# A change to a kernel

A Trainium2 kernel in Tile. Each change is traced through the code before it is run; then its result is given, and at the end why.

## The inputs

The reference program's inputs, by name, type and shape:

~~~text
L0_attn_x: float32 [8, 512, 128]
L0_attn_W_q: float32 [128, 128]
L0_attn_b_q: float32 [128]
L0_attn_W_k: float32 [128, 128]
L0_attn_b_k: float32 [128]
L0_attn_W_v: float32 [128, 128]
L0_attn_b_v: float32 [128]
L0_attn_W_o: float32 [128, 128]
L0_attn_b_o: float32 [128]
L0_attn_rel_k_table: float32 [5, 8]
L0_attn_rel_v_table: float32 [5, 8]
L0_ffn_Wqkv: float32 [6, 128, 3072]
L0_ffn_q_scale: float32 [6, 64]
L0_ffn_k_scale: float32 [6, 64]
L0_ffn_Wo: float32 [6, 1024, 128]
L0_ffn_ln_g: float32 [6, 128]
L0_ffn_ln_b: float32 [6, 128]
L0_ffn_W1: float32 [6, 128, 682]
L0_ffn_b1: float32 [6, 682]
L0_ffn_W2: float32 [6, 341, 128]
L0_ffn_b2: float32 [6, 128]
~~~

## The kernel

This version passes the check below. Parts that the changes do not touch are left out, as marked.

~~~python
import math
from contextlib import ExitStack
import numpy as np
import concourse.bass as bass
import concourse.tile as tile
from concourse import mybir
from concourse._compat import with_exitstack
from concourse.masks import make_identity
F32 = mybir.dt.float32
F32R = mybir.dt.float32r
BF16 = mybir.dt.bfloat16
I32 = mybir.dt.int32
AF = mybir.ActivationFunctionType
ALU = mybir.AluOpType
AX = mybir.AxisListType
PSUM = bass.MemoryType.PSUM
P = 128
B, S, E = 8, 512, 128
NT = S // P
NEG = -1.0e30
AH, AD = 16, 8
VW = AH * (AD + 1) + 32 - (AD + 1)
INV = 1.0 / math.sqrt(AD)
PSA = (2, 3, 2)
LEAD = 55
LAG = 3
OFF = (-34, -19, -13, -12, -9, -1, 6, 7, 3, 3, -3, 14, 27, -23)
ENG = dict(ou="A", qs="V", ks="V", mask="P", p6=7)
EARLY = (1, 2)
EARLY_N = 17
DEPTH = 6
H, D = 16, 64
INNER = H * D
W = 32
ORDERS = (
    "p0 p1 v0 f s0 w2 + p2 f p3 q0 f f q1 s1 w2 k0 v1 w1 a0 r a1 w1 k1 v2 v3",
    "p0 s0 w2 p1 p2 v0 q0 f p3 f + f q1 s1 w2 k0 v1 w1 a0 r a1 w1 k1 v2 v3 f",
    "p0 p1 s0 w2 v0 v1 f p2 q0 q1 p3 s1 w2 k0 w1 + a0 r a1 w1 k1 v2 v3",
    "p0 p1 s0 w2 v0 f p2 q0 + q1 p3 v1 s1 w2 k0 w1 a0 r a1 w1 k1 v2 v3",
)
PSB = (2, 6)
VAR = {'Z': '', 'N': '', 'C': '0', 'D': 0, 'hl': 'P', 'xl': 'P', 'fl': 'P', 'v': 'AAAA', 'q': 'AA', 'k': 'AA', 'pr': 'P', 'R5': 0, 'lo2': 'V'}
NW = P // W
QK_SCALE = 8.0
DFF = int(E * 4 * 2 / 3)
FCH = [(c, min(P, DFF - c)) for c in range(0, DFF, P)]
LN_EPS = 1e-5
LATE = ((slice(0, E // 2), 0), (slice(E // 2, E), 1))
RSQRT = float(0x5F3759DF)
def rsqrt(nc, y, x, t, s=None):
    v = nc.vector
    v.tensor_scalar(y.bitcast(I32), x.bitcast(I32), -0.5, RSQRT, ALU.mult, ALU.add)
    v.tensor_mul(t, x, y)
    v.tensor_mul(t, t, y)
    if s is None:
        v.scalar_tensor_tensor(t, t, -10 / 3, t, ALU.add, ALU.mult)
    else:
        v.tensor_scalar_add(s, t, -10 / 3)
        v.tensor_mul(t, t, s)
    v.scalar_tensor_tensor(y, t, 5.0, y, ALU.add, ALU.mult)
    v.tensor_mul(t, x, y)
    v.scalar_tensor_tensor(t, t, -0.5 * (3 / 8) ** 3, y, ALU.mult, ALU.mult)
    v.scalar_tensor_tensor(y, t, 1.5 * (3 / 8), y, ALU.add, ALU.mult)
@with_exitstack
def kernel_body(ctx: ExitStack, tc: tile.TileContext, i: dict, out: bass.AP):
    nc = tc.nc
    const = ctx.enter_context(tc.tile_pool(name="const", bufs=1))
    state = ctx.enter_context(tc.tile_pool(name="state", bufs=1))
    ident = const.tile([P, P], F32, name="ident")
    make_identity(nc, ident)
    ident_b = const.tile([P, P], BF16, name="ident_b")
    nc.vector.tensor_copy(ident_b, ident)
    xt = state.tile([P, B, S + 1], F32, name="xt")
    nc.vector.memset(xt[:, :, 0:1], 0.0)
    spare = {}
    layers = local_layers(tc, i, ident, ident_b, xt, out, spare)
    rel_attention(tc, i, ident, ident_b, xt, out, layers, spare)
    for _ in layers:
        pass
@with_exitstack
def rel_attention(ctx: ExitStack, tc, i, ident, ident_b, xt, out, layers, spare):
    nc = tc.nc
    cp = ctx.enter_context(tc.tile_pool(name="a_const", bufs=1))
    p2 = ctx.enter_context(tc.tile_pool(name="a_p2", bufs=2))
    p6 = ctx.enter_context(tc.tile_pool(name="a_p6", bufs=ENG["p6"]))
    p9 = ctx.enter_context(tc.tile_pool(name="a_p9", bufs=9))
    ps_e = ctx.enter_context(tc.tile_pool(name="a_e", bufs=PSA[1], space=PSUM))
    ps_t = ctx.enter_context(tc.tile_pool(name="a_t", bufs=PSA[2], space=PSUM))
    ps_o = ctx.enter_context(tc.tile_pool(name="a_o", bufs=1, space=PSUM))
    spare["pool"] = ps_t
    before = ExitStack()
    bp = before.enter_context(tc.tile_pool(name="a_before", bufs=2, side="right"))
    ps_s = before.enter_context(tc.tile_pool(name="a_s", bufs=PSA[0], space=PSUM, side="right"))
    work = {}
    def rows(x, b):
        return x[b].rearrange("(t p) e -> p t e", p=P)
    def fetch(b):
        x = p2.tile([P, NT, E], F32, name="a_x", bufs=1)
        nc.sync.dma_start(out=x, in_=rows(i["x"], b))
        work[b] = {"x": x, "own": [], "v": [], "kv": [], "q": [], "mx": {}, "p": {}}
    def fetch_again(b):
        x = work[b]["x"] = p2.tile([P, NT, E], F32, name="a_res", bufs=1)
        nc.sync.dma_start(out=x, in_=rows(i["x"], b))
        nc.gpsimd.tensor_add(x, x, bias["o"].unsqueeze(1).to_broadcast([P, NT, E]))
    fetch(0)
    weights = cp.tile([P, 4 * E], F32, name="a_weights")
    nc.scalar.dma_start(out=weights, in_=i["a_weights"])
    wqkv, wo = weights[:, : 3 * E], weights[:, 3 * E :]
    given = cp.tile([P, 4 * E + 6 * AD], F32, name="a_biases")
    nc.sync.dma_start(out=given, in_=i["a_biases"].partition_broadcast(P))
    bias = {n: given[:, k * E : (k + 1) * E] for k, n in enumerate("qkvo")}
    for k, n in enumerate(("k0", "k1", "k2", "v0", "v1", "v2")):
        bias[n] = bp.tile([P, E], F32, name=f"a_bias_{n}", bufs=1)
        nc.gpsimd.tensor_add(
            bias[n].rearrange("p (h d) -> p h d", d=AD),
            bias[n[0]].rearrange("p (h d) -> p h d", d=AD),
            given[:, 4 * E + k * AD : 4 * E + (k + 1) * AD]
            .unsqueeze(1)
            .to_broadcast([P, AH, AD]),
        )
    masks = p2.tile([P, 2 * (P + 1) + 1], F32, name="a_masks", tag="a_res", bufs=1)
    nc.scalar.dma_start(out=masks, in_=i["a_masks"])
    masks_b = cp.tile([P, 2 * (P + 1)], BF16, name="a_masks_b")
    nc.gpsimd.tensor_copy(masks_b, masks[:, : 2 * (P + 1)])
    mask, maskT = masks_b[:, : P + 1], masks_b[:, P + 1 :]
    first = cp.tile([P, 1], F32, name="a_first")
    nc.gpsimd.tensor_copy(first, masks[:, 2 * (P + 1) :])
    last = (B - 1) % 3
    qz, kTs = [], []
    for n in range(3):
        pool = cp if n == last else bp
        qz.append(pool.tile([P, 4, 4, S], F32R, name=f"a_qz{n}", bufs=1))
        kTs.append(pool.tile([P, 4, S], F32R, name=f"a_kT{n}", bufs=1))
    qs, ks = [], []
    for n in range(2):
        t = bp.tile([P, AH, 32], F32, name=f"a_qs{n}", bufs=1)
        nc.gpsimd.memset(t[:, :, 3 * AD :], 0.0)
        qs.append(t)
    for n in range(2):
        t = bp.tile([P, AH, 32], F32, name=f"a_ks{n}", bufs=1)
        nc.gpsimd.memset(t[:, :, 3 * AD :], 0.0)
        nc.gpsimd.memset(t[:, :, 3 * AD : 3 * AD + 2], 1.0)
        ks.append(t)
    vs = [cp.tile([P, NT, VW], F32, name=f"a_v{n}") for n in range(2)]
    xT = bp.tile([P, S + 1], F32, name="a_xT", bufs=1)
    nc.gpsimd.memset(xT[:, 0:1], 0.0)
    zero = bp.tile([P, 1], F32, name="a_zero", bufs=1)
    nc.gpsimd.memset(zero, 0.0)
    def clear(n):
        for j in range(4):
            for g in range(4):
                if n == 1:
                    nc.scalar.copy(qz[n][:, j, g], zero.to_broadcast([P, S]))
                    continue
                engine = nc.vector if n == 0 and g % 2 else nc.gpsimd
                engine.memset(qz[n][:, j, g].bitcast(F32), 0.0)
    def clear_values():
        for v in vs:
            nc.gpsimd.memset(v, 0.0)
            nc.gpsimd.memset(v[:, :, AD : AH * (AD + 1) : AD + 1], 1.0)
    def of_head(v, t):
        return v[:, t, : AH * (AD + 1)].rearrange("p (h d) -> p h d", d=AD + 1)[:, :, 0:AD]
    def heads(t):
        return t.rearrange("p (h d) -> p h d", d=AD)
    def wide(t):
        return t.unsqueeze(2).to_broadcast([P, AH, AD])
    def twice(t):
        return heads(t).unsqueeze(2).to_broadcast([P, AH, 2, AD])
    def turn(src):
        tr = ps_t.tile([P, 4, P], F32, name="a_turn_ps", tag="t")
        for g in range(4):
            nc.tensor.transpose(
                tr[:, g, :], src[:, 4 * g : 4 * g + 4, :].rearrange("p h r -> p (h r)"), ident
            )
        return tr
    def norm(b):
        x = work[b]["x"]
        bn = bp.tile([P, NT, 6], F32, name="a_bn")
        mv = bp.tile([P, NT, 2], F32, name="a_mv")
# ... lines 180 to 182 left out
        var = bp.tile([P, NT], F32, name="a_var")
        nc.vector.tensor_scalar_add(var, mv[:, :, 1], LN_EPS)
        rstd = bp.tile([P, NT], F32, name="a_rstd")
        rsqrt(nc, rstd, var, bp.tile([P, NT], F32, name="a_rt"))
# ... lines 187 to 190 left out
    def turn_x(b):
        tr = ps_t.tile([P, NT, P], F32, name="a_xn_ps", tag="t")
        for t in range(NT):
            nc.tensor.transpose(tr[:, t, :], work[b]["x"][:, t, :], ident)
        nc.scalar.copy(xT[:, 1 : S + 1], tr.rearrange("p t q -> p (t q)"))
        for r, c in LATE:
            nc.scalar.copy(xt[r, b, c : c + S], tr[r])
    def project(b, t):
        w = work[b]
        ps = ps_t.tile([P, 3, E], F32, name="a_tok_ps", tag="t")
        nc.tensor.matmul(
            ps.rearrange("p a e -> p (a e)"),
            lhsT=xT[:, 1 + t * P : 1 + (t + 1) * P],
            rhs=wqkv,
            start=True,
            stop=True,
        )
        ps1 = ps_t.tile([P, 2, E], F32, name="a_tok1_ps", tag="t")
        nc.tensor.matmul(
            ps1.rearrange("p a e -> p (a e)"),
            lhsT=xT[:, t * P : (t + 1) * P],
            rhs=wqkv[:, E:],
            start=True,
            stop=True,
        )
        q = bp.tile([P, E], F32, name="a_q", bufs=3)
        nc.vector.tensor_add(q, ps[:, 0, :], bias["q"])
        k0 = bp.tile([P, E], F32, name="a_k0")
        nc.vector.tensor_add(k0, ps[:, 1, :], bias["k0"])
        kv = bp.tile([P, 2, E], F32, name="a_kv", bufs=4)
        nc.scalar.copy(kv, ps[:, 1:3, :])
        kv1 = bp.tile([P, 2, E], F32, name="a_kv1", bufs=4)
        nc.scalar.copy(kv1, ps1)
        w["kv"].append((kv, kv1))
        qr, kr = qs[t % 2], ks[t % 2]
        hi = qr[:, :, 0 : 2 * AD].rearrange("p h (a d) -> p h a d", a=2)
        nc.scalar.copy(hi.bitcast(F32R), twice(q))
        (nc.gpsimd if ENG["qs"]=="P" else nc.vector).tensor_sub(qr[:, :, 2 * AD : 3 * AD].bitcast(F32R), heads(q), qr[:, :, 0:AD])
        hi = kr[:, :, 0 : 4 * AD].rearrange("p h (a d) -> p h a d", a=4)[:, :, 0:3:2, :]
        nc.scalar.copy(hi.bitcast(F32R), twice(k0))
        (nc.gpsimd if ENG["ks"]=="P" else nc.vector).tensor_sub(kr[:, :, AD : 2 * AD].bitcast(F32R), heads(k0), kr[:, :, 0:AD])
        w["q"].append(q)
    def own(b, t):
        w = work[b]
        q, (kv, kv1) = w["q"][t], w["kv"][t]
        k1 = bp.tile([P, E], F32, name="a_k1", bufs=1)
        k2 = bp.tile([P, E], F32, name="a_k2", bufs=1)
        nc.gpsimd.tensor_add(k1, kv1[:, 0, :], bias["k1"])
        nc.gpsimd.tensor_add(k2, kv[:, 0, :], bias["k2"])
        s = p9.tile([P, 2, AH], F32, name="a_s")
        nc.gpsimd.tensor_mul(k1, k1, q)
        nc.gpsimd.tensor_mul(k2, k2, q)
        nc.vector.tensor_reduce(s[:, 0, :], heads(k1), AX.X, ALU.add)
        nc.vector.tensor_reduce(s[:, 1, :], heads(k2), AX.X, ALU.add)
        if t == 0:
            nc.vector.tensor_scalar_add(s[:, 0, :], s[:, 0, :], first)
        w["own"].append(s)
    def turn_q(b, t):
        q = bp.tile([P, 4, P], F32, name="a_qT", bufs=1)
        nc.scalar.copy(q.bitcast(F32R), turn(qs[t % 2]))
        for j in range(4):
            r = slice(32 * j, 32 * j + 32)
            nc.sync.dma_start(
                out=qz[b % 3][r, j, :, t * P : (t + 1) * P].bitcast(F32), in_=q[r]
            )
    def turn_k(b, t):
        w = work[b]
        if t == 0:
            w["kT"] = kTs[b % 3]
        nc.scalar.copy(w["kT"][:, :, t * P : (t + 1) * P], turn(ks[t % 2]))
    def maxima(b, t, g):
        w = work[b]
        if g == 0:
            w["mx"][t] = bp.tile([P, AH], F32, name="a_mx")
        n = (t + 1) * P
        m = {1: 4, 2: 2, 3: 1, 4: 1}[t + 1]
        first_key = max(t * P - 1, 0)
        width = n - first_key
        for j in range(0, 4, m):
            sc = ps_s.tile([P, S], F32, name="a_sc_ps")
            sc = sc[:, : m * n].rearrange("p (a k) -> p a k", a=m)
            nc.tensor.matmul(
                sc[:, :, first_key:],
                lhsT=ident_b,
                rhs=mask[:, P + 1 - width :].unsqueeze(1).to_broadcast([P, m, width]),
                start=True,
                stop=False,
                skip_group_check=True,
            )
            for a in range(m):
                nc.tensor.matmul(
                    sc[:, a, :],
                    lhsT=qz[b % 3][:, j + a, g, t * P : n],
                    rhs=w["kT"][:, g, :n],
                    start=False,
                    stop=a == m - 1,
                    skip_group_check=True,
                )
            h = 4 * g + j
            nc.vector.reduce_max(w["mx"][t][:, h : h + m], sc, axis=AX.X)
            yield
    def take_off(b, t):
        w = work[b]
        s, mx = w["own"][t], w["mx"].pop(t)
        nc.vector.tensor_max(mx, mx, s[:, 0, :])
        nc.vector.tensor_max(mx, mx, s[:, 1, :])
        nm = bp.tile([P, AH], F32, name="a_nm")
        nc.vector.tensor_scalar_mul(nm, mx, -1.0)
        parts = w["parts"] = bp.tile([P, 4, 2, 4], F32, name="a_parts")
        hi, lo = (parts[:, :, n, :].rearrange("p j g -> p g j") for n in range(2))
        of = nm.rearrange("p (g j) -> p g j", j=4)
        nc.vector.tensor_copy(hi.bitcast(F32R), of)
        nc.vector.tensor_sub(lo.bitcast(F32R), of, hi)
        nc.vector.tensor_add(s, s, nm.unsqueeze(1).to_broadcast([P, 2, AH]))
        nc.scalar.activation(s, s, AF.Exp, scale=INV)
    def turn_maxima(b, t):
        tr = ps_t.tile([32, P], F32, name="a_nm_ps", tag="t")
        nc.tensor.transpose(tr, work[b]["parts"].rearrange("p j r g -> p (j r g)"), ident)
        nmT = bp.tile([32, P], F32, name="a_nmT")
        nc.scalar.copy(nmT.bitcast(F32R), tr)
        for j in range(4):
            r = 32 * j + 3 * AD
            nc.sync.dma_start(
                out=qz[b % 3][r : r + 2, j, :, t * P : (t + 1) * P].bitcast(F32),
                in_=nmT[8 * j : 8 * j + 8, :],
            )
    def value(b, t):
        w = work[b]
        kv, kv1 = w["kv"][t]
        nc.gpsimd.tensor_add(of_head(vs[b % 2], t), heads(kv[:, 1, :]), heads(bias["v0"]))
        v = p9.tile([P, E], F32, name="a_vo")
        v1 = bp.tile([P, E], F32, name="a_v1", bufs=1)
        s = w["own"][t]
        nc.gpsimd.tensor_add(v, kv1[:, 1, :], bias["v1"])
        nc.gpsimd.tensor_add(v1, kv[:, 1, :], bias["v2"])
        nc.gpsimd.tensor_mul(heads(v), heads(v), wide(s[:, 0, :]))
        nc.gpsimd.tensor_mul(heads(v1), heads(v1), wide(s[:, 1, :]))
        nc.gpsimd.tensor_add(v, v, v1)
        w["v"].append(v)
    def exponentials(b, g, c):
        w = work[b]
        n = S - c * P
        m = {4: 1, 3: 1, 2: 2, 1: 4}[NT - c]
        width = min(n, P + 1)
        prs = w["p"][g, c] = []
        for j in range(0, 4, m):
            ps = ps_e.tile([P, S], F32, name="a_st_ps")
            ps = ps[:, : m * n].rearrange("p (a k) -> p a k", a=m)
            for a in range(m):
                nc.tensor.matmul(
                    ps[:, a, :],
                    lhsT=w["kT"][:, g, c * P : (c + 1) * P],
                    rhs=qz[b % 3][:, j + a, g, c * P :],
                    start=a == 0,
                    stop=a == m - 1,
                    skip_group_check=True,
                )
            pr = p6.tile([P, S], F32, name="a_p")
            pr = pr[:, : m * n].rearrange("p (a k) -> p a k", a=m)
            nc.scalar.activation(pr, ps, AF.Exp, scale=INV)
            nc.gpsimd.affine_select(
                out=pr[:, :, :width],
                in_=pr[:, :, :width],
                pattern=[[0, m], [1, width]],
                compare_op=ALU.is_ge,
                fill=0.0,
                base=-2,
                channel_multiplier=-1,
            )
            prs += [pr[:, a, :] for a in range(m)]
            yield
    def product(b, g, c):
        w = work[b]
        if (g, c) == (0, 0):
            w["sum"] = p2.tile([P, 4, S], F32, name="a_ou", bufs=1)
        if c == 0:
            w["o"] = ps_o.tile([P, S], F32, name="a_o_ps")
        o = w["o"]
        for j, pr in enumerate(w["p"].pop((g, c))):
            h = (4 * g + j) * (AD + 1)
            nc.tensor.matmul(
                o[32 * j : 32 * j + 32, c * P :],
                lhsT=vs[b % 2][:, c, h : h + 32],
                rhs=pr,
                start=(c == 0),
                stop=(c == NT - 1),
                skip_group_check=True,
            )
        if c == NT - 1:
            (nc.scalar.copy if ENG["ou"][g % len(ENG["ou"])] == "A" else nc.vector.tensor_copy)(w["sum"][:, g, :], o)
    def join(b, t):
        w = work[b]
        s, v = w["own"][t], w["v"][t]
        tr = ps_t.tile([P, 4, P], F32, name="a_ou_ps", tag="t")
        for g in range(4):
            nc.tensor.transpose(tr[:, g, :], w["sum"][:, g, t * P : (t + 1) * P], ident)
        got = tr.rearrange("p g (h d) -> p (g h) d", d=32)
        rs = p2.tile([P, AH], F32, name="a_rs")
        nc.vector.tensor_add(rs, s[:, 0, :], s[:, 1, :])
        nc.vector.tensor_add(rs, rs, got[:, :, AD])
        nc.vector.reciprocal(rs, rs)
        nc.vector.tensor_add(heads(v), got[:, :, 0:AD], heads(v))
        nc.gpsimd.tensor_mul(heads(v), heads(v), wide(rs))
    def turn_joined(b):
        w = work[b]
        tr = ps_t.tile([P, NT, P], F32, name="a_oT_ps", tag="t")
        for t in range(NT):
            nc.tensor.transpose(tr[:, t, :], w["v"][t], ident)
        w["oT"] = p2.tile([P, NT, P], F32, name="a_oT", tag="a_x", bufs=1)
        nc.scalar.copy(w["oT"], tr)
    def give(b):
        w = work.pop(b)
        y = ps_t.tile([P, NT, E], F32, name="a_y_ps", tag="t")
        for t in range(NT):
            nc.tensor.matmul(y[:, t, :], lhsT=w["oT"][:, t, :], rhs=wo, start=True, stop=True)
        x = w["x"]
        nc.vector.tensor_add(x, x, y)
        nc.sync.dma_start(out=rows(out, b), in_=x)
    units = 44
    starts = (0, 4, 12, 28)
    due = {}
    def at(u, step, *args):
        due.setdefault(u, []).append((step, args))
    for b in range(B):
        u = units * b
        if b:
            at(u - LEAD - 40, fetch, b)
        at(u - LEAD + OFF[0], norm, b)
        at(u - LEAD + OFF[13], turn_x, b)
        for t in range(NT):
            v = u - LEAD + starts[t]
            at(v + OFF[1], project, b, t)
            at(v + OFF[2], own, b, t)
            at(v + OFF[3], turn_q, b, t)
            at(v + OFF[4], turn_k, b, t)
            v = u - LEAD + (starts + (units,))[t + 1]
            at(v + OFF[5], take_off, b, t)
            at(v + OFF[6], turn_maxima, b, t)
            at(v + OFF[7], value, b, t)
            at(u + units + OFF[8] + OFF[9] * t, join, b, t)
        at(u + units + OFF[10], fetch_again, b)
        at(u + units + OFF[11], turn_joined, b)
        at(u + units + OFF[12], give, b)
        for g in range(4):
            for c, k in enumerate((4, 8, 10, 11)):
                at(u + 11 * g + k - 1 + LAG, product, b, g, c)
    u = units * (B - 1)
    at(u, before.close)
    for n in range(EARLY_N):
        at(u + EARLY[0] + EARLY[1] * n, next, layers)
    at(-LEAD + OFF[1], clear, 0)
    at(-LEAD - 8, clear_values)
    at(-LEAD - 7, clear, 1)
    at(-LEAD + 20, clear, 2)
    def maxima_of(b):
        for t in range(NT):
            for g in range(4):
                yield from maxima(b, t, g)
    def exponentials_of(b):
        for g in range(4):
            for c in range(NT):
                yield from exponentials(b, g, c)
    maxs, exps = iter(()), iter(())
    with tc.manual_schedule(engines={nc.tensor.engine}):
        for u in range(min(due), max(due) + 1):
            b, k = divmod(u, units)
            if k == 0 and 0 <= b < B:
                exps = exponentials_of(b)
            next(exps, None)
            todo = due.get(u, [])
            for step, args in todo:
                if step is product:
                    step(*args)
            b, k = divmod(u + LEAD, units)
            if k == 0 and 0 <= b < B:
                maxs = maxima_of(b)
            next(maxs, None)
            for step, args in todo:
                if step is not product:
                    step(*args)
def local_layers(tc, i, ident, ident_b, xt, out, spare):
    with ExitStack() as ctx:
        yield from steps_of_layers(ctx, tc, i, ident, ident_b, xt, out, spare)
def steps_of_layers(ctx, tc, i, ident, ident_b, xt, out, spare):
    nc = tc.nc
    def pool(name, bufs, **kw):
        return ctx.enter_context(tc.tile_pool(name=name, bufs=bufs, reuse_waits="tile", **kw))
    first = ExitStack()
    spare["qk"] = first.enter_context(
        tc.tile_pool(name="b_qk", bufs=2, reuse_waits="tile", space=PSUM, side="right")
    )
    wp = pool("b_w", 2, side="right")
    w1p = pool("b_w1", 1, side="right")
    w3p = pool("b_w3", 3, side="right")
    pq = pool("b_pq", 2, side="right")
    last = {}
    def eng(c):
        return nc.gpsimd if c == "P" else nc.vector
    def ecopy(c):
        return nc.scalar.copy if c == "A" else nc.vector.tensor_copy
    def in_turn(step):
        ins = step.ins
        if "any" in last:
            tc.add_manual_dep(
                ins,
                last["any"].name,
                mybir.DependencyInfo(mybir.DependencyClass.NoSync, mybir.DependencyReason.DATA),
                reason="one table at a time",
            )
        last["any"] = ins
    def split(hi, lo, x, lo_engine=None):
        nc.scalar.copy(hi, x)
        (lo_engine or nc.vector).tensor_sub(lo, x, hi.bitcast(F32))
    def root_tile(n):
        x = spare["pool"].tile([P, 2, n], F32, name="root_ps", tag=spare.get("tag", "t"))
        return x[:, 0], x[:, 1]
    def product(ps, lhs, rhs):
        (ah, al), (bh, bl) = lhs, rhs
        nc.tensor.matmul(ps, lhsT=ah, rhs=bh, start=True, stop=False)
        nc.tensor.matmul(ps, lhsT=ah, rhs=bl, start=False, stop=False)
        nc.tensor.matmul(ps, lhsT=al, rhs=bh, start=False, stop=True)
    def load(l):
        w = {}
        w["1"] = [p2.tile([P, 2 * DFF], F32R, name=f"w1_{k}", bufs=1) for k in ("hi", "lo")]
        for c in range(0, 2 * DFF, DFF):
            raw = wp.tile([P, DFF], F32, name="w1", tag="raw", bufs=2)
            nc.sync.dma_start(out=raw, in_=i["W1"][l, :, c : c + DFF])
            split(*(x[:, c : c + DFF] for x in w["1"]), raw)
        if VAR["D"]:
            raw = wp.tile([P, len(FCH), E], F32, name="w2", tag="raw", bufs=2)
        else:
            raw = w["2f"] = p2.tile([P, len(FCH), E], F32, name="w2", bufs=1)
        if VAR["D"]: w["2"] = [p2.tile([P, len(FCH), E], F32R, name=f"w2_{k}", bufs=1) for k in ("hi", "lo")]
        for n, (c, m) in enumerate(FCH):
            nc.sync.dma_start(out=raw[:m, n, :], in_=i["W2"][l, c : c + m, :])
        for n, (c, m) in enumerate(FCH if VAR["D"] else ()):
            split(*(x[:m, n] for x in w["2"]), raw[:m, n])
        w["g"] = p2.tile([P, 3], F32, name="wg")
        for n, k in enumerate(("ln_g", "ln_b", "b2")):
            nc.sync.dma_start(out=w["g"][:, n : n + 1], in_=i[k][l].unsqueeze(1))
        w["b1"] = p2.tile([P, 2, len(FCH)], F32, name="wb1")
        for a in range(2):
            for n, (c, m) in enumerate(FCH):
                nc.sync.dma_start(
                    out=w["b1"][:m, a, n : n + 1],
                    in_=i["b1"][l, a * DFF + c : a * DFF + c + m].unsqueeze(1),
                )
        return w
    def load_scales(l):
        sc = w1p.tile([P, 4, D], F32, name="wsc")
        nc.sync.dma_start(
            out=sc.rearrange("p a d -> p (a d)"), in_=i["scales"][l].partition_broadcast(P)
        )
        return sc
    def load_table(t, sc):
        rot = w1p.tile([P, 4, D], F32, name=f"wrot{t}")
        nc.sync.dma_start(out=rot, in_=i["trig"][:, :, t])
        nc.gpsimd.tensor_mul(rot, rot, sc)
        return rot
    def load_projection(l, n):
        halves = []
        for c in (2 * n, 2 * n + 1):
            raw = wp.tile([P, 512], F32, name="wqk_raw", tag="raw", bufs=2)
            nc.sync.dma_start(out=raw, in_=i["Wqk"][l, c])
            hi = w1p.tile([P, 512], F32R, name=f"wqk_hi{c}")
            lo = w1p.tile([P, 512], F32R, name=f"wqk_lo{c}")
            split(hi, lo, raw)
            halves.append((hi, lo))
        return halves
    def load_values(l):
        joint[l] = []
        for m in range(2):
            wv = wp.tile([P, 2, 2, P], F32, name="wv_raw", tag="raw", bufs=2)
            nc.sync.dma_start(out=wv, in_=i["WvT"][l, m])
            wo = wp.tile([P, 2, 2, E], F32, name="wo_raw", tag="raw", bufs=2)
            nc.sync.dma_start(out=wo, in_=i["Wo"][l, m])
            if l == 0:
                yield
            hi = w3p.tile([P, 2, 4, E], F32R, name="wvo_hi")
            lo = w3p.tile([P, 2, 4, E], F32R, name="wvo_lo")
# ... lines 571 to 573 left out
            banks = [
                spare["pool"].tile([P, 2, 2, P], F32, name="wvo_ps", tag=spare.get("tag", "t"))
                for _ in range(2)
            ]
            for j in range(2):
                for g in range(2):
                    for p, ps in enumerate(banks):
                        r = slice(D * p, D * p + D)
                        nc.tensor.matmul(
                            ps[:, j, g, :],
                            lhsT=wv[r, j, g, :],
                            rhs=wo[r, j, g, :],
                            start=True,
                            stop=True,
                        )
            for p, ps in enumerate(banks):
                split(hi[:, :, 2 * p : 2 * p + 2, :], lo[:, :, 2 * p : 2 * p + 2, :], ps)
            yield
            yield
    def shifted(b):
        hi = pq.tile([P, S], F32R, name="xs_hi")
        lo = pq.tile([P, S], F32R, name="xs_lo")
        split(hi, lo, xt[:, b, 0:S], eng(VAR["xl"]))
        return hi, lo
    def halves(xs, t):
        return [x[:, t * P : (t + 1) * P] for x in xs]
    def project(n, c):
        part, a = divmod(c, 2)
        l, b, t = tiles[n]
        if c == 0:
            ready[n] = {"ss": pq.tile([P, 2, H], F32, name="ss")}
        if a == 0:
            ready[n][part] = [
                pq.tile([P, H, 2, D // 2], F32, name="q", bufs=4),
                pq.tile([P, H, 2, D // 2], F32, name="rot", bufs=3),
                pq.tile([P, 2, H, D // 2], F32, name="sq"),
# ... lines 610 to 614 left out
        )
        def wide(x):
            return x.unsqueeze(1).to_broadcast([P, H, D // 2])
        ps = spare["qk"].tile([P, H, D // 2], F32, name="qk_ps", tag=spare.get("tag", "qk"))
        product(ps.rearrange("p h d -> p (h d)"), halves(xs, t), w[a])
        nc.vector.tensor_mul(q[:, :, a], ps, wide(cos[:, a, :]))
        nc.vector.tensor_mul(v[:, :, 1 - a], ps, wide(sin[:, 1 - a, :]))
        nc.scalar.activation(sq[:, a], ps, AF.Square)
        if a == 0:
            return
        nc.gpsimd.tensor_add(q, q, v)
        if str(part) in VAR["C"]:
            nc.gpsimd.tensor_add(sq[:, 0], sq[:, 0], sq[:, 1])
            nc.vector.tensor_reduce(ss[:, part, :], sq[:, 0], AX.X, ALU.add)
        else:
            nc.vector.tensor_reduce(
                ss[:, part, :], sq.rearrange("p a h d -> p h a d"), AX.XY, ALU.add
            )
        ready[n][part] = q.rearrange("p h a d -> p h (a d)")
    def normalise(n):
        ss = ready[n]["ss"]
        x, t = root_tile(2 * H)
        r = pq.tile([P, 2, H], F32, name="rn")
        nc.vector.tensor_scalar_max(x, ss.rearrange("p m h -> p (m h)"), 1e-24)
        rsqrt(nc, r.rearrange("p m h -> p (m h)"), x, t, pq.tile([P, 2 * H], F32, name="rn_s"))
        for m in range(2):
            q = ready[n][m]
            nc.gpsimd.tensor_mul(q, q, r[:, m, :].unsqueeze(2).to_broadcast([P, H, D]))
    def turn_q(n, c):
        if c == 0:
            turned[n] = {"q": p2.tile([P, H // 2, P], F32, name="qT")}
        turn(ready[n][0], c, turned[n]["q"], "q")
    def turn_k(n, c):
        t = tiles[n][2]
        turned[n]["k"] = keys[:, :, t * P : W + (t + 1) * P]
        turn(ready[n][1], c, turned[n]["k"][:, :, W : W + P], "k")
        if c == 1:
            del ready[n]
    def turn(q, c, dst, what):
        tr = ps_x.tile([P, 4, P], F32, name="qkT_ps", tag="x")
        for m in range(4):
            hp = 4 * c + m
            nc.tensor.transpose(
                tr[:, m, :], q[:, 2 * hp : 2 * hp + 2, :].rearrange("p h d -> p (h d)"), ident
            )
        ecopy(VAR[what][c])(dst[:, 4 * c : 4 * c + 4, :], tr)
    def scores(n, g):
        t = tiles[n][2]
        if g == 0:
            probs[n] = {
                "pr": p2.tile([P, 2, 2, NW, 2 * W], F32, name="pr"),
                "mx": p2.tile([P, 2, 2, NW], F32, name="mx"),
                "sm": p2.tile([P, 2 * 2 * NW], F32, name="sm"),
            }
        pr, mx, sm = (probs[n][k] for k in ("pr", "mx", "sm"))
        qT, kT = turned[n]["q"], turned[n]["k"]
        mask = masks[:, 0 if t == 0 else 1].rearrange("p w k -> p (w k)")
        banks = [ps_sc.tile([P, NW, 2 * W], F32, name="sc_ps") for _ in range(2)]
# ... lines 673 to 711 left out
        eng(VAR["pr"]).tensor_mul(flat, flat, sm.unsqueeze(2).to_broadcast([P, 16, 2 * W]))
        pT = p2.tile([P, 2, 2, NW, 2, W], F32, name="pT")
# ... lines 714 to 717 left out
    def values(n, j):
        l, b, t = tiles[n]
        if j == 0:
            valued[n] = [vp.tile([P, 2, 2, E], F32, name="vw") for _ in range(NW)]
        ps = ps_x.tile([P, 512], F32, name="v_ps", tag="x")
        product(ps, halves(streams[l, b], t), joint[l][j])
        v = p3.tile([P, 512], F32, name="v")
# ... lines 725 to 730 left out
    def attend(n, p):
        t, pT = tiles[n][2], probs[n]
        if p == 0:
            attended[n] = ps_x.tile([P, E], F32, name="y_ps", tag="x")
# ... lines 735 to 752 left out
        ys = p2.tile([P, E], F32, name="ys")
        nc.scalar.copy(ys, y)
        attended[n] = ys
    def add(n):
        l, b, t = tiles[n]
        yT = ps_x.tile([P, P], F32, name="yT_ps", tag="x")
        nc.tensor.transpose(yT, attended.pop(n), ident)
        for r, c in LATE:
            at = xt[r, b, c + t * P : c + (t + 1) * P]
            nc.vector.tensor_add(at, at, yT[r])
    def feed_forward(l, b, w):
        if l == DEPTH - 1:
            res = wp.tile([P, NT, E], F32, name="res", tag="raw", bufs=2)
            nc.sync.dma_start(out=res, in_=token_rows(b))
        xs = p1.tile([P, S], F32, name="fx")
        hi = p1.tile([P, S], F32R, name="fx_hi")
        lo = p1.tile([P, S], F32R, name="fx_lo")
        split(hi, lo, xt[:, b, 0:S], eng(VAR["fl"]))
        yield
        mean = ps_x.tile([P, S], F32, name="mean_ps", tag="x")
# ... lines 773 to 775 left out
        sq = p1.tile([P, S], F32, name="fsq")
        nc.scalar.activation(sq, xs, AF.Square)
        yield
        var = ps_x.tile([P, NT], F32, name="var_ps", tag="x")
# ... lines 780 to 789 left out
        rstd = p1.tile([P, NT], F32, name="rstd")
        rsqrt(nc, rstd, ve, vt, p1.tile([P, NT], F32, name="rstd_s"))
        parts = [p1.tile([P, NT], F32R, name=f"rstd_{n}") for n in ("hi", "lo")]
# ... lines 793 to 795 left out
        dg = [p3.tile([P, NT, P], F32R, name="dg", tag="h", bufs=4) for _ in range(2)]
# ... lines 797 to 802 left out
        wide = ps_x.tile([P, S], F32, name="rstd_ps", tag="x")
# ... lines 804 to 813 left out
        hi = p1.tile([P, S], F32R, name="fx_hi")
        lo = p1.tile([P, S], F32R, name="fx_lo")
# ... lines 816 to 819 left out
        for n, (c, m) in enumerate(FCH):
            gate = ps_x.tile([P, S], F32, name="gate_ps", tag="x")
# ... lines 822 to 824 left out
        for n, (c, m) in enumerate(FCH):
            h = p3.tile([P, S], F32, name="h", bufs=4)
# ... lines 827 to 832 left out
        for n, (c, m) in enumerate(FCH):
            yield
            h = hidden[n]
            val = ps_x.tile([P, S], F32, name="val_ps", tag="x")
# ... lines 837 to 842 left out
            hh = p1.tile([P, S], F32R, name="hh", tag=("fx", "fsq", "fx_hi")[n])
            hl = p3.tile([P, S], F32R, name="hl", tag="h", bufs=4)
# ... lines 845 to 847 left out
        y = ps_x.tile([P, S], F32, name="f_ps", tag="x")
# ... lines 849 to 865 left out
    def token_rows(b):
        return out[b].rearrange("(t p) e -> p t e", p=P)
    def finish(b, res):
        for r, c in LATE:
            tr = ps_x.tile([P, NT, E // 2], F32, name="fin_ps", tag="x")
            for t in range(NT):
                nc.tensor.transpose(
                    tr[:, t], xt[r, b, c + t * P : c + (t + 1) * P], ident[r, r]
                )
            nc.vector.tensor_add(res[:, :, r], res[:, :, r], tr)
        nc.sync.dma_start(out=token_rows(b), in_=res)
    tiles = [(l, b, t) for l in range(DEPTH) for b in range(B) for t in range(NT)]
# ... lines 878 to 880 left out
    def have(n):
        return 0 <= n < len(tiles)
# ... lines 883 to 897 left out
    cp = pool("b_const", 1)
# ... lines 899 to 906 left out
    mask_f = p1.tile([P, 2, NW, 2 * W], F32, name="mask_f", tag="fsq")
    nc.sync.dma_start(out=mask_f, in_=i["b_mask"])
    masks = cp.tile([P, 2, NW, 2 * W], BF16, name="masks")
    nc.vector.tensor_copy(masks, mask_f)
    keys = cp.tile([P, H // 2, W + S], F32, name="kT")
    nc.vector.memset(keys[:, :, 0:W], 0.0)
    ones = cp.tile([P, P], F32R, name="ones")
    nc.vector.memset(ones.bitcast(F32), 1.0)
    mean_w = cp.tile([P, 1], F32, name="mean_w")
# ... lines 916 to 969 left out
    scale = base[None, :] ** ((pos - S // 2) / (W // 2)).astype(np.float64)[:, None]
# ... lines 971 to 988 left out
def kernel(**inputs):
# ... lines 990 to 992 left out
    def side(*names):
        return np.concatenate([given[f"L0_attn_{n}"] for n in names], -1)
# ... lines 995 to 1029 left out
    for n, a in arrays.items():
        feeds[f"in_{n}"] = a
        args[n] = nc.dram_tensor(
            f"in_{n}", a.shape, mybir.dt.from_np(a.dtype), kind="ExternalInput"
        ).ap()
    out = nc.dram_tensor("out_0", (B, S, E), F32, kind="ExternalOutput").ap()
# ... lines 1036 to 1040 left out
~~~

## The check

Each version is built for the chip and then run in the instruction-level simulator with its race detector on. The run must end, and the outputs must be finite and agree with the reference within bounds. A version can fail by a data race, a semaphore race, a deadlock, NaN or inf, wrong values, a read of memory that it has not written, or a refusal by the build. The simulator fills memory that was never written with NaN and refuses most reads of bytes that still belong to an earlier tile. Tile gives a tile its slot at its first write; tiles of one tag take their slots in the order in which the code first writes them, while other ready work may be reordered; a deadlock over slots is found when the kernel is built.

## Change 1, to the kernel above

~~~diff
--- before.py
+++ after.py
@@ -23,9 +23,10 @@
 INV = 1.0 / math.sqrt(AD)
 PSA = (2, 3, 2)
 LEAD = 55
+HELD = 14
 LAG = 3
 OFF = (-34, -19, -13, -12, -9, -1, 6, 7, 3, 3, -3, 14, 27, -23)
-ENG = dict(ou="A", qs="V", ks="V", mask="P", p6=7)
+ENG = dict(ou="A", qs="P", ks="P", mask="P", p6=7)
 EARLY = (1, 2)
 EARLY_N = 17
 DEPTH = 6
@@ -120,16 +121,16 @@
         )
     masks = p2.tile([P, 2 * (P + 1) + 1], F32, name="a_masks", tag="a_res", bufs=1)
     nc.scalar.dma_start(out=masks, in_=i["a_masks"])
-    masks_b = cp.tile([P, 2 * (P + 1)], BF16, name="a_masks_b")
-    nc.gpsimd.tensor_copy(masks_b, masks[:, : 2 * (P + 1)])
-    mask, maskT = masks_b[:, : P + 1], masks_b[:, P + 1 :]
+    mask = bp.tile([P, S], F32, name="a_mask", bufs=1)
+    nc.gpsimd.memset(mask, 0.0)
+    nc.gpsimd.tensor_copy(mask[:, S - P - 1 :], masks[:, : P + 1])
     first = cp.tile([P, 1], F32, name="a_first")
     nc.gpsimd.tensor_copy(first, masks[:, 2 * (P + 1) :])
     last = (B - 1) % 3
-    qz, kTs = [], []
+    qTs, kTs = [], []
     for n in range(3):
         pool = cp if n == last else bp
-        qz.append(pool.tile([P, 4, 4, S], F32R, name=f"a_qz{n}", bufs=1))
+        qTs.append(pool.tile([P, 4, S], F32R, name=f"a_qT{n}", bufs=1))
         kTs.append(pool.tile([P, 4, S], F32R, name=f"a_kT{n}", bufs=1))
     qs, ks = [], []
     for n in range(2):
@@ -144,16 +145,6 @@
     vs = [cp.tile([P, NT, VW], F32, name=f"a_v{n}") for n in range(2)]
     xT = bp.tile([P, S + 1], F32, name="a_xT", bufs=1)
     nc.gpsimd.memset(xT[:, 0:1], 0.0)
-    zero = bp.tile([P, 1], F32, name="a_zero", bufs=1)
-    nc.gpsimd.memset(zero, 0.0)
-    def clear(n):
-        for j in range(4):
-            for g in range(4):
-                if n == 1:
-                    nc.scalar.copy(qz[n][:, j, g], zero.to_broadcast([P, S]))
-                    continue
-                engine = nc.vector if n == 0 and g % 2 else nc.gpsimd
-                engine.memset(qz[n][:, j, g].bitcast(F32), 0.0)
     def clear_values():
         for v in vs:
             nc.gpsimd.memset(v, 0.0)
@@ -237,71 +228,67 @@
         k2 = bp.tile([P, E], F32, name="a_k2", bufs=1)
         nc.gpsimd.tensor_add(k1, kv1[:, 0, :], bias["k1"])
         nc.gpsimd.tensor_add(k2, kv[:, 0, :], bias["k2"])
-        s = p9.tile([P, 2, AH], F32, name="a_s")
+        s = p9.tile([P, 3, AH], F32, name="a_s", bufs=13)
         nc.gpsimd.tensor_mul(k1, k1, q)
         nc.gpsimd.tensor_mul(k2, k2, q)
-        nc.vector.tensor_reduce(s[:, 0, :], heads(k1), AX.X, ALU.add)
-        nc.vector.tensor_reduce(s[:, 1, :], heads(k2), AX.X, ALU.add)
+        nc.vector.tensor_reduce(s[:, 1, :], heads(k1), AX.X, ALU.add)
+        nc.vector.tensor_reduce(s[:, 2, :], heads(k2), AX.X, ALU.add)
         if t == 0:
-            nc.vector.tensor_scalar_add(s[:, 0, :], s[:, 0, :], first)
+            nc.vector.tensor_scalar_add(s[:, 1, :], s[:, 1, :], first)
         w["own"].append(s)
     def turn_q(b, t):
-        q = bp.tile([P, 4, P], F32, name="a_qT", bufs=1)
-        nc.scalar.copy(q.bitcast(F32R), turn(qs[t % 2]))
-        for j in range(4):
-            r = slice(32 * j, 32 * j + 32)
-            nc.sync.dma_start(
-                out=qz[b % 3][r, j, :, t * P : (t + 1) * P].bitcast(F32), in_=q[r]
-            )
+        nc.scalar.copy(qTs[b % 3][:, :, t * P : (t + 1) * P], turn(qs[t % 2]))
     def turn_k(b, t):
         w = work[b]
         if t == 0:
             w["kT"] = kTs[b % 3]
         nc.scalar.copy(w["kT"][:, :, t * P : (t + 1) * P], turn(ks[t % 2]))
-    def maxima(b, t, g):
+    def maxima(b, t):
         w = work[b]
-        if g == 0:
-            w["mx"][t] = bp.tile([P, AH], F32, name="a_mx")
+        s = w["own"][t]
         n = (t + 1) * P
         m = {1: 4, 2: 2, 3: 1, 4: 1}[t + 1]
-        first_key = max(t * P - 1, 0)
-        width = n - first_key
-        for j in range(0, 4, m):
-            sc = ps_s.tile([P, S], F32, name="a_sc_ps")
-            sc = sc[:, : m * n].rearrange("p (a k) -> p a k", a=m)
-            nc.tensor.matmul(
-                sc[:, :, first_key:],
-                lhsT=ident_b,
-                rhs=mask[:, P + 1 - width :].unsqueeze(1).to_broadcast([P, m, width]),
-                start=True,
-                stop=False,
-                skip_group_check=True,
-            )
-            for a in range(m):
-                nc.tensor.matmul(
-                    sc[:, a, :],
-                    lhsT=qz[b % 3][:, j + a, g, t * P : n],
-                    rhs=w["kT"][:, g, :n],
-                    start=False,
-                    stop=a == m - 1,
-                    skip_group_check=True,
-                )
-            h = 4 * g + j
-            nc.vector.reduce_max(w["mx"][t][:, h : h + m], sc, axis=AX.X)
-            yield
+        for g in range(0, 4, m):
+            for j in range(4):
+                r = slice(32 * j, 32 * j + 32)
+                sc = ps_s.tile([P, S], F32, name="a_sc_ps")
+                sc = sc[:, : m * n].rearrange("p (a k) -> p a k", a=m)
+                for a in range(m):
+                    nc.tensor.matmul(
+                        sc[:, a, :],
+                        lhsT=qTs[b % 3][r, g + a, t * P : n],
+                        rhs=w["kT"][r, g + a, :n],
+                        start=a == 0,
+                        stop=a == m - 1,
+                        skip_group_check=True,
+                    )
+                for a in range(m):
+                    h = 4 * (g + a) + j
+                    nc.vector.tensor_tensor_reduce(
+                        out=sc[:, a, :],
+                        in0=sc[:, a, :],
+                        in1=mask[:, S - n :],
+                        scale=1.0,
+                        scalar=-3.0e38,
+                        op0=ALU.add,
+                        op1=ALU.max,
+                        accum_out=s[:, 0, h : h + 1],
+                    )
+                yield
     def take_off(b, t):
         w = work[b]
-        s, mx = w["own"][t], w["mx"].pop(t)
-        nc.vector.tensor_max(mx, mx, s[:, 0, :])
-        nc.vector.tensor_max(mx, mx, s[:, 1, :])
+        s = w["own"][t]
         nm = bp.tile([P, AH], F32, name="a_nm")
-        nc.vector.tensor_scalar_mul(nm, mx, -1.0)
+        nc.vector.tensor_reduce(
+            nm, s.rearrange("p a h -> p h a"), AX.X, ALU.max, negate=True
+        )
         parts = w["parts"] = bp.tile([P, 4, 2, 4], F32, name="a_parts")
         hi, lo = (parts[:, :, n, :].rearrange("p j g -> p g j") for n in range(2))
         of = nm.rearrange("p (g j) -> p g j", j=4)
         nc.vector.tensor_copy(hi.bitcast(F32R), of)
         nc.vector.tensor_sub(lo.bitcast(F32R), of, hi)
-        nc.vector.tensor_add(s, s, nm.unsqueeze(1).to_broadcast([P, 2, AH]))
+        s = s[:, 1:3, :]
+        nc.gpsimd.tensor_add(s, s, nm.unsqueeze(1).to_broadcast([P, 2, AH]))
         nc.scalar.activation(s, s, AF.Exp, scale=INV)
     def turn_maxima(b, t):
         tr = ps_t.tile([32, P], F32, name="a_nm_ps", tag="t")
@@ -311,7 +298,7 @@
         for j in range(4):
             r = 32 * j + 3 * AD
             nc.sync.dma_start(
-                out=qz[b % 3][r : r + 2, j, :, t * P : (t + 1) * P].bitcast(F32),
+                out=qTs[b % 3][r : r + 2, :, t * P : (t + 1) * P].bitcast(F32),
                 in_=nmT[8 * j : 8 * j + 8, :],
             )
     def value(b, t):
@@ -323,29 +310,33 @@
         s = w["own"][t]
         nc.gpsimd.tensor_add(v, kv1[:, 1, :], bias["v1"])
         nc.gpsimd.tensor_add(v1, kv[:, 1, :], bias["v2"])
-        nc.gpsimd.tensor_mul(heads(v), heads(v), wide(s[:, 0, :]))
-        nc.gpsimd.tensor_mul(heads(v1), heads(v1), wide(s[:, 1, :]))
+        nc.gpsimd.tensor_mul(heads(v), heads(v), wide(s[:, 1, :]))
+        nc.gpsimd.tensor_mul(heads(v1), heads(v1), wide(s[:, 2, :]))
         nc.gpsimd.tensor_add(v, v, v1)
+        nc.gpsimd.tensor_add(s[:, 0, :], s[:, 1, :], s[:, 2, :])
         w["v"].append(v)
     def exponentials(b, g, c):
         w = work[b]
         n = S - c * P
         m = {4: 1, 3: 1, 2: 2, 1: 4}[NT - c]
         width = min(n, P + 1)
-        prs = w["p"][g, c] = []
-        for j in range(0, 4, m):
+        for j in range(4):
+            r = slice(32 * j, 32 * j + 32)
             ps = ps_e.tile([P, S], F32, name="a_st_ps")
             ps = ps[:, : m * n].rearrange("p (a k) -> p a k", a=m)
             for a in range(m):
                 nc.tensor.matmul(
                     ps[:, a, :],
-                    lhsT=w["kT"][:, g, c * P : (c + 1) * P],
-                    rhs=qz[b % 3][:, j + a, g, c * P :],
+                    lhsT=w["kT"][r, g + a, c * P : (c + 1) * P],
+                    rhs=qTs[b % 3][r, g + a, c * P :],
                     start=a == 0,
                     stop=a == m - 1,
                     skip_group_check=True,
                 )
-            pr = p6.tile([P, S], F32, name="a_p")
+            if m == 1:
+                pr = p6.tile([P, S], F32, name="a_p")
+            else:
+                pr = p6.tile([P, S], F32, name="a_held", bufs=HELD)
             pr = pr[:, : m * n].rearrange("p (a k) -> p a k", a=m)
             nc.scalar.activation(pr, ps, AF.Exp, scale=INV)
             nc.gpsimd.affine_select(
@@ -357,7 +348,8 @@
                 base=-2,
                 channel_multiplier=-1,
             )
-            prs += [pr[:, a, :] for a in range(m)]
+            for a in range(m):
+                w["p"].setdefault((g + a, c), []).append(pr[:, a, :])
             yield
     def product(b, g, c):
         w = work[b]
@@ -373,10 +365,10 @@
                 lhsT=vs[b % 2][:, c, h : h + 32],
                 rhs=pr,
                 start=(c == 0),
-                stop=(c == NT - 1),
+                stop=(c == 1),
                 skip_group_check=True,
             )
-        if c == NT - 1:
+        if c == 1:
             (nc.scalar.copy if ENG["ou"][g % len(ENG["ou"])] == "A" else nc.vector.tensor_copy)(w["sum"][:, g, :], o)
     def join(b, t):
         w = work[b]
@@ -386,8 +378,7 @@
             nc.tensor.transpose(tr[:, g, :], w["sum"][:, g, t * P : (t + 1) * P], ident)
         got = tr.rearrange("p g (h d) -> p (g h) d", d=32)
         rs = p2.tile([P, AH], F32, name="a_rs")
-        nc.vector.tensor_add(rs, s[:, 0, :], s[:, 1, :])
-        nc.vector.tensor_add(rs, rs, got[:, :, AD])
+        nc.vector.tensor_add(rs, got[:, :, AD], s[:, 0, :])
         nc.vector.reciprocal(rs, rs)
         nc.vector.tensor_add(heads(v), got[:, :, 0:AD], heads(v))
         nc.gpsimd.tensor_mul(heads(v), heads(v), wide(rs))
@@ -432,23 +423,22 @@
         at(u + units + OFF[11], turn_joined, b)
         at(u + units + OFF[12], give, b)
         for g in range(4):
-            for c, k in enumerate((4, 8, 10, 11)):
-                at(u + 11 * g + k - 1 + LAG, product, b, g, c)
+            for c, k in enumerate((4, 8, 6, 7)):
+                at(u + 12 + 8 * g + k - 1 + LAG, product, b, g, c)
     u = units * (B - 1)
     at(u, before.close)
     for n in range(EARLY_N):
         at(u + EARLY[0] + EARLY[1] * n, next, layers)
-    at(-LEAD + OFF[1], clear, 0)
     at(-LEAD - 8, clear_values)
-    at(-LEAD - 7, clear, 1)
-    at(-LEAD + 20, clear, 2)
     def maxima_of(b):
         for t in range(NT):
-            for g in range(4):
-                yield from maxima(b, t, g)
+            yield from maxima(b, t)
     def exponentials_of(b):
+        yield from exponentials(b, 0, 3)
+        for g in (0, 2):
+            yield from exponentials(b, g, 2)
         for g in range(4):
-            for c in range(NT):
+            for c in range(2):
                 yield from exponentials(b, g, c)
     maxs, exps = iter(()), iter(())
     with tc.manual_schedule(engines={nc.tensor.engine}):
~~~

### Trace

1. Hunks in order.
- Constants: `HELD = 14`; `qs` and `ks` move to "P".
- Mask: bf16 `masks_b` becomes F32 `a_mask` [P, 512] in `bp`.
- `qz` [P,4,4,S] becomes `qTs` [P,4,S], three of them; `zero` and `clear` go.
- `own`: `a_s` becomes [P,3,AH], bufs 13, with the sums in rows 1 and 2.
- `turn_q` copies straight to `qTs`; the `a_qT` staging tile and its four DMAs go.
- `maxima`: K=32 row slices, no mask matmul, `tensor_tensor_reduce` into `s[:, 0]`.
- `take_off`: one negated reduce, add on gpsimd. `turn_maxima`: new target. `value`: writes `s[:, 0]`.
- `exponentials`: K=32 slices, tag `a_held`. `product`: last chunk is c==1. `join`: reads `s[:, 0]`.
- Product times and the generator order change.

2. Do the gpsimd subtractions have legal operands? `qr`, `kr`, `q` and `k0` are all SBUF tiles, so GpSimd's lack of a PSUM port does not matter. Output as F32R on gpsimd already occurs in `split(..., eng(VAR["xl"]))`. The `take_off` add uses `s` and `nm`, both SBUF.

3. Mask width. `mask[:, S - n :]`: t=0 has n=128, columns 384..511, which are mask columns 1..128 since the copy starts at 383. The old code used `mask[:, P+1-128:]`, the same columns. t=1: n=256, columns 256..511, of which 256..382 are the memset zeros. t=3: all 512. Every read byte is written by the memset or the copy.

4. Are all `qTs` rows written before a read? `qs` rows 24..31 of each head are memset to 0, rows 0..23 come from `project`, and the transposes place head 4g+j on partitions 32j..32j+31. `turn_q` writes all 128 partitions of block t. During `maxima(b, t)` rows 24 and 25 of block t are still zero, because `turn_maxima` comes at v+6 after that block's maxima. Later t reads only its own query block. Dropping `clear` therefore leaves nothing unwritten: the zeros once separated four heads under K=128, and the K=32 slice now does so.

5. Row tiles. For j=0..3 operands start at 0, 32, 64, 96, each a legal row position. The Trainium skill says that different row tiles must not write one PSUM bank at once. `sc` and `ps` are each [P, 512] F32, a full 2 KiB bank, and every `a` inside one tile has the same j. The next j takes another tile; reuse of a slot needs the DVE or ACT reader of the old tile finished, which itself follows the old matmuls. No two row tiles overlap in a bank. `start=a == 0` clears the bank's bits, and later `a` columns overwrite.

6. `tensor_tensor_reduce`: one PSUM input, one SBUF input, 4-byte output in place in PSUM, accumulator in SBUF. That meets the one-PSUM-input rule. Columns h=4(g+a)+j: t=0 gives 0..15 over four trips; t=1 uses g=0,2 with a=0,1; t=2,3 use g=0..3. All 16 are filled. The result of `max` with floor -3.0e38 stays finite, query 0 holding about -1e30. The exact builder contract for this call and for `negate=True` is not printed; read plainly, the latter gives minus the maximum, what `nm` was.

7. Yields of `maxima`: 4, 8, 16, 16, matching `starts` 0, 4, 12, 28 and 44. `take_off` sits one unit before the next start, after `next(maxs)` in that unit, and the last reduce precedes its yield. Complete.

8. Can `a_s` starve? Own times for a batch at u: -68, -64, -56, -40; joins: 47, 50, 53, 56. The batch at u+88 writes at 20, 24, 32, 48. At 32 there are 4+4+3=11 live; at 48, t=0 of the first is joined, so 3+4+4=11. With 13 slots, no wait depends on later PE work, which matters since `maxima` now needs `s`.

9. Exponentials: units 0..3 (0,3); 4..7 (0,2); 8..11 (2,2); then (g,0) at 12+8g..15+8g and (g,1) at 16+8g..19+8g, 44 in all. Products: c=0 at 18+8g, c=2 at 20+8g, c=3 at 21+8g, c=1 at 22+8g. For g=0: 18, 20, 21, 22, all after their tiles. For g=3: 42, 44, 45, 46. Start is c==0 over all 512 columns, and the copy follows c==1. Joins begin at 47. Appending by j keeps the list order that `enumerate` expects.

10. Held slots: 12 per batch. Next batch writes at 44..47; the (0,2) tiles were freed at 28, the (2,2) at 36 and 44, the (0,3) at 45. At unit 44 nine are live; the third new tile, at 46, comes after everything old is consumed. `a_p`: at unit 18 tiles 12..18 make seven, exactly `p6=7`, then four free; unit 22 repeats that. No cycle.

11. Does the later product collide with `vs[b % 2]`? `value(b,0)` is at u-44; `product(b-2,3,0)` at u-88+42=u-46. For t=1: u-36 against u-42. For t=2: u-20 against u-44. Reads precede overwrites in code order. The sum tile is rewritten at u+66, after the last join at 56.

12. `before.close` at batch 7: 7%3=1 equals `last`, so its `qTs` and `kTs` are in `cp`; batch 6's exponentials end one unit earlier; `mask` is last used at u-12.

13. Space past that point: left about 100,836 B before, changed by -24,576 -516 +28,672 +1,344, giving about 105,760. Visible early right pools come to about 96,000, total near 201,800 of about 212,800. Pools opened in left-out lines cannot be added.

14. Softmax sums: `value` stores s1+s2 in row 0 after the exponentials and after `take_off` read the maxima there; `join` adds `got[:, :, AD]`. Same sum as before.

15. No fault found. The riskiest new access is the K=32 matmul set from four row tiles, closed by `sc = ps_s.tile([P, S]...)` inside the j loop, one bank per j. What remains is builder acceptance of the new reduce forms and unseen pool sizes. The forecast is a pass.

Verdict before the run: it passes the check (chance of passing: 82 in 100).

### Result

The version passed the check. It also gave the right result on a Trainium2 chip.

## Why change 1 passed

A near version deadlocked:

~~~text
DeadlockException: Deadlock detected!
Tile a_res_2378 (needed by I-2379, InstDMACopy from kernel.py::104) is waiting for a slot of tag 'a_res' (without tag= or offset=, a tile's tag is its name) of pool 'a_p2' (bufs=1); all of that tag's slots are held by a_res_1555.
Tile a_s_1262 (needed by I-1265, InstTensorReduce from kernel.py::234) is waiting for a slot of tag 'a_s' (without tag= or offset=, a tile's tag is its name) of pool 'a_p9' (bufs=9); all of that tag's slots are held by a_s_1182, a_s_214, a_s_236, a_s_277, a_s_461, a_s_594, a_s_645, a_s_713, a_s_952.
[cut]
~~~

From that version to this one:

~~~diff
--- before.py
+++ after.py
@@ -229,5 +229,5 @@
         nc.gpsimd.tensor_add(k1, kv1[:, 0, :], bias["k1"])
         nc.gpsimd.tensor_add(k2, kv[:, 0, :], bias["k2"])
-        s = p9.tile([P, 3, AH], F32, name="a_s")
+        s = p9.tile([P, 3, AH], F32, name="a_s", bufs=13)
         nc.gpsimd.tensor_mul(k1, k1, q)
         nc.gpsimd.tensor_mul(k2, k2, q)
@@ -366,8 +366,8 @@
                 rhs=pr,
                 start=(c == 0),
-                stop=(c == NT - 1),
+                stop=(c == 1),
                 skip_group_check=True,
             )
-        if c == NT - 1:
+        if c == 1:
             (nc.scalar.copy if ENG["ou"][g % len(ENG["ou"])] == "A" else nc.vector.tensor_copy)(w["sum"][:, g, :], o)
     def join(b, t):
~~~

The easiest place to break was the lifetime of `a_s`. Before the change, the masked maxima went to `a_mx`, and `a_s` was first needed by the PE order through `take_off` and `turn_maxima`. For the batch at u+88, the first two `turn_maxima` steps fall at 43 and 51. At 43 exactly 4+4+1=9 tiles are live; by 51 the joins at 47 and 50 have freed two.

Now `accum_out=s[:, 0, h : h + 1]` makes each maxima step need its `a_s`. Maxima for t=1 start at unit 37, when eight tiles of the two older batches are held until `join` begins at 47. The tile needed is the tenth. Its reductions cannot drain the `a_sc_ps` tiles (`PSA[0]` is 2), so the manually ordered PE stops before the transposes of the first join.

The near version shows this: nine `a_s` tiles hold every slot, and `a_s_1262` waits at an InstTensorReduce. By the order of the ids it is likely the second tile of the third batch. The `a_res` wait is likely a consequence. `bufs=13` covers the peak of 11. The other lines that differ, `stop=(c == 1)` and `if c == 1:`, have no part in this wait: they move the copy of `a_o_ps` behind the c==1 product, which now comes last, and without them the copy would miss that chunk. The rule, from the code and the message: a slot must not wait on a release that the fixed PE order places behind its own consumer.

The trace in hindsight. The forecast was right. Step 8 decided it: it recounted the own and join times, found 11 live tiles at units 32 and 48 against 13 slots, and named the new dependence of `maxima` on `s`. It did not mention the two `a_sc_ps` slots that turn the wait into a PE stall. One detail of step 10 is false: no (2,2) tile is freed at 36, because each holds the columns of g=2 and g=3 and is released only after the product at 44. Its count of nine live tiles at unit 44 already assumes this, so the conclusion stands.

The pass settles step 6's doubt about acceptance of `tensor_tensor_reduce` and `negate=True`, and step 13's about space; the chip run confirms the result on hardware. Step 6's value near -1e30 rested on mask contents not printed.

To carry over. When a change makes an earlier instruction write into a tile that lives until a late consumer, recount that tag's live tiles at the new first need, and check whether the engine order places the releasing step behind it.
